# A change to a kernel

A Trainium2 kernel in Tile. Each change is traced through the code before it is run; then its result is given, and at the end why.

## The inputs

From the reference program:

~~~python
kernel_name = 'mk_xattn_seq_d1_seqx_r2_879c67'
_drawn_inputs = setup_inputs
def setup_inputs(seed: int=0):
    np.random.seed(seed)
    _w = jnp.asarray
    def _rec_inputs():
        import jax
        import jax.numpy as jnp
        _rk = jax.random.key(seed)
        x = 7.22e-05 + 1 * jax.random.normal(jax.random.fold_in(_rk, 1), (32, 256, 1024), jnp.float32)
        _lenS = 256 - jax.random.randint(jax.random.fold_in(_rk, 7), (32,), 0, max(1, 256 // 4) + 1, jnp.int32)
        _lenS2 = 256 - jax.random.randint(jax.random.fold_in(_rk, 8), (32,), 0, max(1, 256 // 4) + 1, jnp.int32)
        _ctx_2048P = jax.random.normal(jax.random.fold_in(_rk, 11), (32, 16, 1024), jnp.float32)
        _ctx_2048c = jax.random.dirichlet(jax.random.fold_in(_rk, 511), 0.3 * jnp.ones((16,), jnp.float32), (32, 256))
        _ctx_2048t = jnp.einsum('bsk,bkd->bsd', _ctx_2048c, _ctx_2048P)
        _ctx_2048t = _ctx_2048t * jax.lax.rsqrt(jnp.mean(jnp.square(_ctx_2048t)) + 1e-12) * 0.953939
        ctx_2048 = 4.13588e-05 + 0.999923 * (_ctx_2048t + 0.3 * jax.random.normal(jax.random.fold_in(_rk, 611), (32, 256, 1024), jnp.float32))
        return (x, ctx_2048)
    x, ctx_2048 = _rec_inputs()
    def _L0_xattn_setup():
        import jax, jax.numpy as jnp
        import numpy as np
        B, C, N = (8, 256, 1024)
        key = jax.random.key(seed)
        ks = jax.random.split(key, 7)
        s = 1.0 / np.sqrt(C)
        return {'x': jax.random.normal(ks[0], (B, C, N), dtype=jnp.float32), 'y': jax.random.normal(ks[1], (B, C, N), dtype=jnp.float32), 'w_qk': jax.random.normal(ks[2], (C, C), dtype=jnp.float32) * s, 'w_v': jax.random.normal(ks[3], (C, C), dtype=jnp.float32) * s, 'b_v': jax.random.normal(ks[4], (C,), dtype=jnp.float32) * s, 'w_t': jax.random.normal(ks[5], (C, C), dtype=jnp.float32) * s, 'b_t': jax.random.normal(ks[6], (C,), dtype=jnp.float32) * s}
    _L0_xattn_all = _L0_xattn_setup()
    _L0_xattn_in = {k: v for k, v in _L0_xattn_all.items() if k in ('w_qk', 'w_v', 'b_v', 'w_t', 'b_t')}
    del _L0_xattn_all
    return {'x': x, 'ctx_2048': ctx_2048, 'L0_xattn_w_qk': _L0_xattn_in['w_qk'], 'L0_xattn_w_v': _L0_xattn_in['w_v'], 'L0_xattn_b_v': _L0_xattn_in['b_v'], 'L0_xattn_w_t': _L0_xattn_in['w_t'], 'L0_xattn_b_t': _L0_xattn_in['b_t']}
def setup_inputs(seed=0):
    import zlib
    import numpy as np
    out = dict(_drawn_inputs(seed))
    spreads = {}
    factors = {}
    for name, (base, spread) in spreads.items():
        noise = np.random.default_rng([zlib.crc32(name.encode()), seed]).standard_normal(out[name].shape)
        drawn = base * np.exp(spread * noise) if base else spread * noise
        out[name] = jnp.asarray(drawn.astype(out[name].dtype))
    for name, factor in factors.items():
        out[name] = (out[name] * factor).astype(out[name].dtype)
    return out
~~~

## The kernel

This version passes the check below.

~~~python
from contextlib import ExitStack, nullcontext
import concourse.bass as bass
import concourse.tile as tile
from concourse import mybir
from concourse.bass import ts
from concourse.masks import make_identity
from concourse._compat import with_exitstack
F32 = mybir.dt.float32
F32R = mybir.dt.float32r
AF = mybir.ActivationFunctionType
ALU = mybir.AluOpType
AX = mybir.AxisListType
@with_exitstack
def kernel_body(
    ctx: ExitStack,
    tc: tile.TileContext,
    x: bass.AP,
    y: bass.AP,
    w_qk: bass.AP,
    w_v: bass.AP,
    b_v: bass.AP,
    w_t: bass.AP,
    b_t: bass.AP,
    out: bass.AP,
):
    nc = tc.nc
    B, C, N = x.shape
    P = 128
    KC = C // P
    NT = N // P
    MB = 512
    MH = N // MB
    HT = NT // 2
    EPS = 1e-7
    G32 = 32
    NG = P // G32
    NB = N // G32
    UP = 4096.0
    FORMS = 3
    HIGH, LOW, REST = range(FORMS)
    ORDER = (HIGH, REST, LOW)
    const = ctx.enter_context(tc.tile_pool(name="const", bufs=1))
    ps_m = ctx.enter_context(tc.tile_pool(name="ps_m", bufs=1, space=bass.MemoryType.PSUM))
    one = ctx.enter_context(tc.tile_pool(name="one", bufs=1))
    yp = ctx.enter_context(tc.tile_pool(name="yp", bufs=3))
    ep = ctx.enter_context(tc.tile_pool(name="ep", bufs=3))
    rawp = ctx.enter_context(tc.tile_pool(name="rawp", bufs=4))
    sp = ctx.enter_context(tc.tile_pool(name="sp", bufs=4))
    class InOrder:
        def __init__(self, engine):
            self.engine = engine
            self.last = None
        def __getattr__(self, name):
            def call(*args, **kwargs):
                behind = nullcontext() if self.last is None else tc.issue_after(self.last.ins)
                with behind:
                    self.last = getattr(self.engine, name)(*args, **kwargs)
                return self.last
            return call
    pe, dve, act, pool = (InOrder(g) for g in (nc.tensor, nc.vector, nc.scalar, nc.gpsimd))
    load = nc.sync.dma_start
    banks = ps_m.tile([P, 8, MB], F32, name="banks")
    def pair(j):
        return banks[:, 2 * j : 2 * j + 2]
    def flat(p):
        return p.rearrange("p h m -> p (h m)")
    def value(v):
        return v.bitcast(F32)
    def accumulate(into, from_):
        return pool.dma_start(into, from_, accum_op=ALU.add)
    stage = one.tile([P, KC, N], F32, tag="z", name="stage")
    def two(j):
        return stage.rearrange("p k n -> p (k n)")[:, 2 * j * C : 2 * (j + 1) * C].rearrange(
            "p (k c) -> p k c", k=KC
        )
    wqk, wv, wt = two(0), two(1), two(2)
    ident = two(3)[:, 0, :P]
    bt = two(3)[:, 0, P : P + KC].rearrange("p (k o) -> p k o", o=1)
    bv = two(3)[:, 1]
    for k, start in enumerate((load, act.dma_start)):
        start(wqk[:, k], w_qk[ts(k, P)])
    def raw(name):
        return rawp.tile([P, N], F32, tag="raw", name=name)
    def raw_x(name, b, k, by=load):
        to = raw(f"{name}_{b}_{k}")
        by(to, x[b, ts(k, P)])
        return to
    def y_half(b, half):
        return y[b].rearrange("(k p) n -> p k n", p=P)[:, :, ts(half, MB)]
    x0 = [raw_x("x", 0, k) for k in range(KC)]
    load(wt, w_t.rearrange("(k p) c -> p k c", p=P))
    few = const.tile([P, P], F32, name="few")
    dve.memset(few, 0.0)
    parts = const.tile([P, NB, NG + 1], F32, name="parts")
    dve.memset(parts[:, :, NG], EPS)
    sc = const.tile([P, NB, 1], F32, name="sc")
    ubias = const.tile([P, KC, 1], F32, name="ubias")
    xbias = const.tile([P, KC, 1], F32, name="xbias")
    for _ in range(5):
        pe.matmul(banks[:, 7, :P], few, few, start=True, stop=True)
    make_identity(nc, ident)
    work = one.tile([P, 4, KC * C], F32, tag="xe", name="work")
    def area(j):
        return work[:, j].rearrange("p (k c) -> p k c", k=KC)
    class Weights:
        def __init__(self, name, p, by, d):
            self.forms = const.tile([P, FORMS, KC, C], F32R, name=name)
            self.p, self.by, self.d = p, by, d
            self.h, self.l, self.r = (self.forms[:, j] for j in range(FORMS))
        def high(self, at=slice(0, KC)):
            act.mul(self.h[:, at], self.p[:, at], self.by)
        def minus_high(self):
            dve.scalar_tensor_tensor(self.d, self.p, self.by, value(self.h), ALU.mult, ALU.subtract)
        def low(self):
            act.mul(self.l, self.d, UP)
        def rest(self):
            dve.scalar_tensor_tensor(self.r, self.p, self.by, value(self.l), ALU.mult, ALU.subtract)
    def matmul(into, lhs, rhs, start, stop):
        pe.matmul(into, lhs, rhs, start=start, stop=stop, skip_group_check=True)
    class Queries:
        def __init__(self, q):
            self.b, self.half = divmod(q, MH)
            self.from_ = raw(f"y_{self.b}_{self.half}").rearrange("p (k n) -> p k n", k=KC)
            load(self.from_, y_half(self.b, self.half))
        def high(self):
            self.f = yp.tile([P, FORMS, KC, MB], F32R, tag="yf", name=f"yf_{self.b}_{self.half}")
            act.copy(self.f[:, HIGH], self.from_)
        def minus(self):
            act.mul(self.f[:, REST], value(self.f[:, HIGH]), -1.0)
        def rest(self):
            accumulate(self.f[:, REST], y_half(self.b, self.half))
        def scaled(self):
            act.mul(self.f[:, LOW], value(self.f[:, HIGH]), 1.0 / UP)
        def low(self):
            accumulate(value(self.f[:, LOW]), value(self.f[:, REST]))
    class Right:
        def __init__(self, p, forms):
            self.p = flat(p)
            self.forms = forms
        def high(self):
            act.mul(self.forms[0], self.p, 1.0 / UP)
        def low(self):
            dve.scalar_tensor_tensor(
                self.forms[1], value(self.forms[0]), -UP, self.p, ALU.mult, ALU.add
            )
        def rest(self):
            dve.scalar_tensor_tensor(
                self.forms[2], self.p, 1.0 / UP, value(self.forms[1]), ALU.mult, ALU.subtract
            )
    class Batch:
        def __init__(self, b):
            self.b = b
            self.at = b % 2
            self.row, self.ef, self.uf = {}, {}, []
        def load_x(self):
            self.xr = [raw_x("x", self.b, k) for k in range(KC)]
        def x_high(self, k):
            if k == 0:
                self.xf = one.tile([P, FORMS, KC, N], F32R, tag="xf", name=f"xf_{self.b}")
            act.copy(self.xf[:, HIGH, k], self.xr[k])
        def x_rest(self, k):
            pool.tensor_tensor(
                self.xf[:, REST, k], self.xr[k], value(self.xf[:, HIGH, k]), ALU.subtract
            )
        def x_scaled(self, k):
            act.mul(self.xf[:, LOW, k], value(self.xf[:, HIGH, k]), 1.0 / UP)
        def x_low(self, k):
            accumulate(value(self.xf[:, LOW, k]), value(self.xf[:, REST, k]))
        def channels(self, p, w, i):
            for h in range(MH):
                for j in ORDER:
                    for k in range(KC):
                        matmul(
                            p[:, h],
                            w[:, j, k, ts(i, P)],
                            self.xf[:, j, k, ts(h, MB)],
                            j == ORDER[0] and k == 0,
                            j == ORDER[-1] and k == KC - 1,
                        )
        def keys(self, i):
            if i == 0:
                self.gf = one.tile([P, FORMS, KC, N], F32R, tag="gf", name=f"gf_{self.b}")
            p = pair((self.at + i) % 2)
            self.channels(p, gw.forms, i)
            return Right(p, [self.gf[:, j, i] for j in range(FORMS)])
        def first_keys(self, j, k):
            if not hasattr(self, "gf"):
                self.gf = one.tile([P, FORMS, KC, N], F32R, tag="gf", name=f"gf_{self.b}")
            for i in range(KC):
                for h in range(MH):
                    matmul(
                        pair(i)[:, h],
                        gw.forms[:, j, k, ts(i, P)],
                        self.xf[:, j, k, ts(h, MB)],
                        j == ORDER[0] and k == 0,
                        j == ORDER[-1] and k == KC - 1,
                    )
            return [Right(pair(i), [self.gf[:, f, i] for f in range(FORMS)]) for i in range(KC)]
        def values(self, q):
            p = pair(2 if q else 3 if self.b == 0 else self.at)
            for t in range(HT):
                for j in ORDER:
                    for k in range(KC):
                        matmul(
                            p[:, t // 2, ts(t % 2, C)],
                            self.xf[:, j, k, ts(q * HT + t, P)],
                            vw.forms[:, j, k],
                            t % 2 == 0 and j == ORDER[0] and k == 0,
                            j == ORDER[-1] and k == KC - 1,
                        )
            u = one.tile([P, FORMS, HT * C], F32R, tag=f"uf{q}", name=f"uf_{self.b}_{q}")
            self.uf.append(u)
            return Right(p, [u[:, j] for j in range(FORMS)])
        def straight(self, c, to=3):
            self.channels(pair(to), tw, c)
            self.x_from = pair(to)
        def straight_out(self, c, halves=None):
            if not hasattr(self, "xe"):
                self.xe = one.tile([P, KC, N], F32, tag="xe", name=f"xe_{self.b}")
            at = slice(0, MH) if halves is None else halves
            act.activation(
                self.xe[:, c].rearrange("p (h m) -> p h m", h=MH)[:, at],
                self.x_from[:, at],
                AF.Identity,
                bias=xbias[:, c],
                scale=1.0,
            )
        def place(self, n):
            return pair((self.at + 1 + n) % 2)
        def energy(self, n, halves=range(MH)):
            p = self.place(n)
            yf = ys[self.b * MH + n // HT].f
            for h in halves:
                for j in ORDER:
                    for k in range(KC):
                        matmul(
                            p[:, h],
                            yf[:, j, k, ts(n % HT, P)],
                            self.gf[:, j, k, ts(h, MB)],
                            j == ORDER[0] and k == 0,
                            j == ORDER[-1] and k == KC - 1,
                        )
        def lowest(self, n):
            low = sp.tile([P, 1], F32, tag="nm", name=f"nm_{self.b}_{n}")
            dve.tensor_reduce(low, flat(self.place(n)), AX.X, ALU.min)
            self.row[n] = low
        def exp(self, n):
            rs = sp.tile([P, 1], F32, tag="rs", name=f"rs_{self.b}_{n}")
            p = flat(self.place(n))
            act.activation(p, p, AF.Exp, bias=self.row[n], scale=-1.0, accum_out=rs)
            self.row[n] = rs
        def recip(self, n):
            ri = sp.tile([P, 1], F32, tag="ri", name=f"ri_{self.b}_{n}")
            dve.reciprocal(ri, self.row[n])
            self.row[n] = ri
        def high(self, n, h):
            if n not in self.ef:
                self.ef[n] = ep.tile([P, FORMS, N], F32R, tag="ef", name=f"ef_{self.b}_{n}")
            act.mul(self.ef[n][:, HIGH, ts(h, MB)], self.place(n)[:, h], self.row[n])
        def rest(self, n, h):
            f = self.ef[n][:, :, ts(h, MB)]
            dve.scalar_tensor_tensor(
                f[:, REST], self.place(n)[:, h], self.row[n], value(f[:, HIGH]), ALU.mult, ALU.subtract
            )
        def scaled(self, n):
            act.mul(self.ef[n][:, LOW], value(self.ef[n][:, HIGH]), 1.0 / UP)
        def low(self, n):
            f = self.ef[n]
            pool.tensor_tensor(f[:, LOW], value(f[:, LOW]), value(f[:, REST]), ALU.add)
        def share(self, n, halves=range(MH)):
            p, ri = self.place(n), self.row[n]
            if n == 0:
                self.acc = one.tile([P, N], F32, tag="acc", name=f"acc_{self.b}")
            for h in halves:
                a = self.acc[:, ts(h, MB)]
                if n == 0:
                    dve.tensor_scalar(a, p[:, h], ri, None, ALU.mult)
                else:
                    dve.scalar_tensor_tensor(a, p[:, h], ri, a, ALU.mult, ALU.add)
        def forms(self, n):
            for h in range(MH):
                self.high(n, h)
                self.rest(n, h)
            self.scaled(n)
            self.low(n)
        def attention(self, n, parts=None):
            u = self.uf[n // HT][:, :, ts(n % HT, C)]
            for c, h in parts or [(c, h) for c in range(KC) for h in range(MH)]:
                for j in ORDER:
                    matmul(
                        pair(2 + c)[:, h],
                        u[:, j, ts(c, P)],
                        self.ef[n][:, j, ts(h, MB)],
                        n == 0 and j == ORDER[0],
                        n == NT - 1 and j == ORDER[-1],
                    )
        def columns(self):
            dve.tensor_reduce(
                parts[:, :, 0],
                self.acc.rearrange("p (j r) -> p j r", r=G32),
                AX.X,
                ALU.add,
                apply_transpose=True,
            )
        def inverse(self):
            def moved(out_, in_):
                dve.tensor_reduce(out_, in_.unsqueeze(2), AX.X, ALU.add)
            s = sc[:, :, 0]
            for a in range(1, NG):
                moved(parts[:G32, :, a], parts[ts(a, G32), :, 0])
            dve.tensor_reduce(s[:G32], parts[:G32], AX.X, ALU.add)
            dve.reciprocal(s[:G32], s[:G32])
            moved(s[G32 : 2 * G32], s[:G32])
            moved(s[2 * G32 :], s[: 2 * G32])
            rc = one.tile([P, NB, G32], F32, tag="rc", name=f"rc_{self.b}")
            self.rc = rc.rearrange("p j r -> p (j r)")
            dve.transpose(self.rc, sc.to_broadcast([P, NB, G32]))
        def divided(self, c):
            if c == 0:
                self.z = one.tile([P, KC, N], F32, tag="z", name=f"z_{self.b}")
            dve.scalar_tensor_tensor(
                self.z[:, c], flat(pair(2 + c)), ubias[:, c], self.rc, ALU.add, ALU.mult
            )
        def joined(self, c):
            pool.tensor_tensor(self.z[:, c], self.z[:, c], self.xe[:, c], ALU.add)
        def relu(self, c):
            act.activation(self.z[:, c], self.z[:, c], AF.Relu)
        def load_out(self):
            self.xo = [raw_x("xo", self.b, c) for c in range(KC)]
        def put(self, c):
            pool.tensor_tensor(self.z[:, c], self.z[:, c], self.xo[c], ALU.add)
            load(out[self.b, ts(c, P)], self.z[:, c])
        def end_sum(self, c):
            pool.tensor_tensor(self.xo[c], self.xo[c], self.xe[:, c], ALU.add)
        def end_least(self, c):
            act.mul(self.xe[:, c], self.xe[:, c], -1.0)
        def finish(self, c, h):
            if c == 0 and h == 0:
                self.z = one.tile([P, KC, N], F32, tag="z", name=f"z_{self.b}")
            at = ts(h, MB)
            p, zh, xh = pair(2 + c)[:, h], self.z[:, c, at], self.xo[c][:, at]
            final = (c, h) == (KC - 1, MH - 1)
            dve.scalar_tensor_tensor(p, p, ubias[:, c], self.rc[:, at], ALU.add, ALU.mult)
            dve.tensor_tensor(zh, p, self.xe[:, c, at], ALU.max)
            (dve if final else pool).tensor_tensor(zh, zh, xh, ALU.add)
            load(out[self.b, ts(c, P), at], zh)
    def square(into, left, right):
        for i in range(KC):
            for k in range(KC):
                matmul(
                    into[:, i, :C], left[:, k, ts(i, P)], right[:, k], k == 0, k == KC - 1
                )
    ys = {}
    cur = Batch(0)
    load(wv, w_v.rearrange("(k p) c -> p k c", p=P))
    ys[0] = Queries(0)
    load(bv, b_v.rearrange("(o c) -> o c", o=1).to_broadcast([P, C]))
    ys[1] = Queries(1)
    load(bt, b_t.rearrange("(k p o) -> p k o", p=P, o=1))
    square(pair(2), wqk, wqk)
    cur.xf = one.tile([P, FORMS, KC, N], F32R, tag="xf", name="xf_0")
    cur.xr = x0
    xh, xl, xd = (cur.xf[:, j] for j in (HIGH, LOW, REST))
    def x_rest(k):
        dve.tensor_tensor(xd[:, k], x0[k], value(xh[:, k]), ALU.subtract)
    def x_low(k):
        dve.scalar_tensor_tensor(
            xl[:, k], value(xh[:, k]), 1.0 / UP, value(xd[:, k]), ALU.mult, ALU.add
        )
    gw = Weights("gw", pair(2)[:, :, :C], -UP, area(0))
    dve.tensor_copy(xh[:, 0], x0[0])
    x_rest(0)
    for k in range(KC):
        gw.high(ts(k, 1))
    act.copy(xh[:, 1], x0[1])
    gw.minus_high()
    cur.first_keys(HIGH, 0)
    gw.low()
    x_rest(1)
    gw.rest()
    for i in range(KC):
        for k in range(KC):
            pe.transpose(banks[:, 6, i * C + k * P : i * C + (k + 1) * P], wt[:, k, ts(i, P)], ident)
    wtT = one.tile([P, N], F32, tag="acc", name="wtT")[:, : KC * C]
    act.copy(wtT, banks[:, 6])
    cur.first_keys(HIGH, 1)
    x_low(0)
    square(pair(3), wv, wtT.rearrange("p (k c) -> p k c", k=KC))
    cur.first_keys(REST, 0)
    vw = Weights("vw", pair(3)[:, :, :C], -UP, area(1))
    vw.high()
    cur.first_keys(REST, 1)
    x_low(1)
    vw.minus_high()
    product = area(3)
    dve.tensor_tensor(product, wt, bv.unsqueeze(1).to_broadcast([P, KC, C]), ALU.mult)
    vw.low()
    vw.rest()
    wtb = sp.tile([P, KC], F32, tag="wtb", name="wtb")
    dve.tensor_reduce(wtb, product, AX.X, ALU.add)
    dve.tensor_scalar(ubias[:, :, 0], wtb, EPS, None, ALU.mult)
    dve.tensor_tensor(xbias[:, :, 0], bt[:, :, 0], wtb, ALU.subtract)
    y0 = ys[0]
    y0.high()
    cur.first_keys(LOW, 0)
    k0, k1 = cur.first_keys(LOW, 1)
    pool.tensor_tensor(y0.f[:, REST], y0.from_, value(y0.f[:, HIGH]), ALU.subtract)
    k1.high()
    k1.low()
    k0.high()
    k1.rest()
    k0.low()
    k0.rest()
    y0.scaled()
    pool.tensor_tensor(y0.f[:, LOW], value(y0.f[:, LOW]), value(y0.f[:, REST]), ALU.add)
    tw = const.tile([P, FORMS, KC, C], F32R, name="tw")
    th, tl, td = (tw[:, j].rearrange("p k c -> p (k c)") for j in range(FORMS))
    wd = work[:, 2]
    ys[2] = Queries(2)
    first_order = [(1, 0), (1, 1), (0, 0), (0, 1)]
    last = None
    for b in range(B - 1):
        nxt = Batch(b + 1)
        if b == 0:
            v0 = cur.values(0)
            v0.high()
            v1 = cur.values(1)
            v0.low()
            v0.rest()
            act.copy(th, wtT)
            pool.tensor_tensor(wd, wtT, value(th), ALU.subtract)
            ys[1].high()
            v1.high()
            act.mul(tl, wd, UP)
            pool.tensor_tensor(td, wtT, value(tl), ALU.subtract)
            cur.energy(0)
            cur.lowest(0)
            v1.low()
            ys[1].minus()
            ys[1].rest()
            cur.exp(0)
            cur.energy(1)
            cur.recip(0)
            v1.rest()
            cur.forms(0)
            ys[1].scaled()
            ys[1].low()
            cur.lowest(1)
            cur.share(0)
            cur.straight(0)
            cur.exp(1)
            cur.straight_out(0)
            cur.recip(1)
            cur.straight(1, 2)
            for h in range(MH):
                cur.high(1, h)
                cur.rest(1, h)
            cur.straight_out(1)
            cur.scaled(1)
            cur.low(1)
        else:
            v0 = cur.values(0)
            v0.high()
            cur.energy(0)
            cur.lowest(0)
            v0.low()
            v1 = cur.values(1)
            cur.exp(0)
            cur.recip(0)
            v1.high()
            v0.rest()
            cur.forms(0)
            cur.straight(0)
            cur.straight_out(0)
            last.relu(0)
            last.load_out()
            last.put(0)
            cur.share(0)
            v1.low()
            cur.energy(1)
            cur.lowest(1)
            v1.rest()
            cur.exp(1)
            cur.recip(1)
            cur.straight(1)
            cur.straight_out(1, ts(0, 1))
            for h in range(MH):
                cur.high(1, h)
                cur.rest(1, h)
            cur.straight_out(1, ts(1, 1))
            cur.scaled(1)
            cur.low(1)
        nxt.load_x()
        cur.energy(2)
        cur.share(1)
        for n in range(2, NT):
            if n > 2:
                cur.energy(n)
            cur.lowest(n)
            if n > 2:
                cur.share(n - 1)
            cur.exp(n)
            cur.recip(n)
            cur.forms(n)
            cur.attention(n - 2, first_order if b + n == 2 else None)
            if n == 2:
                nxt.x_high(0)
                nxt.x_rest(0)
            elif n == 3:
                nxt.x_high(1)
                nxt.x_rest(1)
                nxt.x_scaled(0)
            elif n == 4:
                nxt.x_scaled(1)
                nxt.x_low(0)
                nxt.x_low(1)
            if last and n == 5:
                last.relu(1)
                last.put(1)
            elif n == 5:
                ys[2].high()
                ys[2].minus()
                ys[2].rest()
            elif n == 6 and not last:
                ys[2].scaled()
                ys[2].low()
        k0 = nxt.keys(0)
        cur.share(NT - 1)
        k0.high()
        k0.low()
        k0.rest()
        cur.columns()
        cur.inverse()
        cur.attention(NT - 2)
        later = [q for q in (2 * b + 3, 2 * b + 4) if q < B * MH]
        k1 = nxt.keys(1)
        for q in later:
            ys[q] = Queries(q)
            ys[q].high()
            ys[q].minus()
            if q == later[0]:
                k1.high()
            ys[q].rest()
            ys[q].scaled()
        k1.low()
        k1.rest()
        cur.attention(NT - 1)
        for c in range(KC):
            cur.divided(c)
            cur.joined(c)
        for q in later:
            ys[q].low()
        last, cur = cur, nxt
    units = [(n, c, h) for n in range(NT - 2) for c in range(KC) for h in range(MH)]
    def attend(count):
        for _ in range(count):
            n, c, h = units.pop(0)
            cur.attention(n, [(c, h)])
    v0 = cur.values(0)
    v0.high()
    cur.energy(0)
    cur.lowest(0)
    v0.low()
    v1 = cur.values(1)
    cur.exp(0)
    cur.recip(0)
    v1.high()
    v0.rest()
    cur.forms(0)
    cur.straight(0)
    cur.straight_out(0)
    last.relu(0)
    last.load_out()
    last.put(0)
    cur.share(0)
    v1.low()
    cur.energy(1)
    cur.lowest(1)
    v1.rest()
    cur.straight(1)
    cur.energy(2)
    cur.exp(1)
    cur.straight_out(1, ts(0, 1))
    cur.recip(1)
    more_ef = one.tile([P, KC, FORMS, N], F32R, tag="xf", name="more_ef")
    for n in (3, 4):
        cur.ef[n] = more_ef[:, n - 3]
    for n in range(1, NT):
        if n > 1:
            cur.exp(n)
            cur.recip(n)
        cur.high(n, 0)
        cur.share(n, [1])
        cur.rest(n, 0)
        if n == 1:
            cur.straight_out(1, ts(1, 1))
        if n + 1 < NT:
            cur.lowest(n + 1)
        cur.high(n, 1)
        cur.share(n, [0])
        cur.rest(n, 1)
        if n + 2 < NT:
            cur.energy(n + 2)
            attend(3)
        cur.scaled(n)
        cur.low(n)
        if n == 2:
            last.relu(1)
            last.put(1)
            cur.load_out()
        elif n == 4:
            cur.end_sum(0)
        elif n == 5:
            cur.end_sum(1)
    attend(len(units))
    cur.columns()
    cur.inverse()
    for c in range(KC):
        cur.end_least(c)
    for c in range(KC):
        for h in range(MH):
            for n in (NT - 2, NT - 1):
                cur.attention(n, [(c, h)])
            cur.finish(c, h)
_INS = [
    "x", "ctx_2048", "L0_xattn_w_qk", "L0_xattn_w_v", "L0_xattn_b_v", "L0_xattn_w_t", "L0_xattn_b_t",
]
_OUTS = [((32, 256, 1024), "float32")]
def kernel(**inputs):
    import numpy as _np
    import concourse.bacc as _bacc
    import concourse.tile as _tile
    from concourse import mybir as _mybir
    from concourse.bass_utils import run_bass_kernel_spmd as _run
    nc = _bacc.Bacc("TRN2", target_bir_lowering=False, num_devices=1)
    arrays, args = {}, []
    for name in _INS:
        a = _np.ascontiguousarray(inputs[name])
        arrays[f"in_{name}_dram"] = a
        args.append(nc.dram_tensor(f"in_{name}_dram", a.shape, _mybir.dt.from_np(a.dtype), kind="ExternalInput").ap())
    for i, (shape, dtype) in enumerate(_OUTS):
        dt = _mybir.dt.from_np(_np.dtype(dtype))
        args.append(nc.dram_tensor(f"out_{i}_dram", shape, dt, kind="ExternalOutput").ap())
    with _tile.TileContext(nc) as tc:
        kernel_body(tc, *args)
    r = _run(nc, [arrays], core_ids=[0])
    got = tuple(r.results[0][f"out_{i}_dram"] for i in range(len(_OUTS)))
    return got[0]
~~~

## The check

Each version is built for the chip and then run in the instruction-level simulator with its race detector on. The run must end, and the outputs must be finite and agree with the reference within bounds. A version can fail by a data race, a semaphore race, a deadlock, NaN or inf, wrong values, a read of memory that it has not written, or a refusal by the build. The simulator fills memory that was never written with NaN and refuses most reads of bytes that still belong to an earlier tile. Tile gives a tile its slot at its first write; tiles of one tag take their slots in the order in which the code first writes them, while other ready work may be reordered; a deadlock over slots is found when the kernel is built. The race detector takes semaphore waits and drains, with what follows from them, as order. Queue order serves between TensorE's matmuls and transposes, except in the row-tile case below; on another engine it does not order a compute instruction's write after an earlier compute instruction's read, whatever the distance. It also counts as data races, when nothing orders them, two engines on one PSUM bank and 32-partition quadrant, reads included; two matmuls from different row tiles of one tiling mode into one bank and quadrant; and two Pool instructions in which different Q7 cores both read or both write the same 16 partitions, the cores being counted from each operand's start partition. A wait on an engine's compute instruction covers its earlier compute instructions. Most reads of SBUF or PSUM bytes last written under another tensor's name are refused, padding included.

## Change 1, to the kernel above

~~~diff
--- before.py
+++ after.py
@@ -91,6 +91,8 @@
     load(wt, w_t.rearrange("(k p) c -> p k c", p=P))
     few = const.tile([P, P], F32, name="few")
     dve.memset(few, 0.0)
+    eps = const.tile([P, NB], F32, name="eps")
+    dve.memset(eps, EPS / NG)
     parts = const.tile([P, NB, NG + 1], F32, name="parts")
     dve.memset(parts[:, :, NG], EPS)
     sc = const.tile([P, NB, 1], F32, name="sc")
@@ -264,8 +266,8 @@
             )
         def scaled(self, n):
             act.mul(self.ef[n][:, LOW], value(self.ef[n][:, HIGH]), 1.0 / UP)
-        def low(self, n):
-            f = self.ef[n]
+        def low(self, n, at=slice(0, None)):
+            f = self.ef[n][:, :, at]
             pool.tensor_tensor(f[:, LOW], value(f[:, LOW]), value(f[:, REST]), ALU.add)
         def share(self, n, halves=range(MH)):
             p, ri = self.place(n), self.row[n]
@@ -312,9 +314,19 @@
             dve.reciprocal(s[:G32], s[:G32])
             moved(s[G32 : 2 * G32], s[:G32])
             moved(s[2 * G32 :], s[: 2 * G32])
+            self.turned()
+        def turned(self):
             rc = one.tile([P, NB, G32], F32, tag="rc", name=f"rc_{self.b}")
             self.rc = rc.rearrange("p j r -> p (j r)")
             dve.transpose(self.rc, sc.to_broadcast([P, NB, G32]))
+        def group_sums(self, into, of, start):
+            pe.matmul(into, few, of, start=start, stop=not start, skip_group_check=True)
+        def end_inverse(self):
+            into = self.place(NT - 2)[:, 0, :NB]
+            self.group_sums(into, eps, True)
+            self.group_sums(into, parts[:, :, 0], False)
+            dve.reciprocal(sc[:, :, 0], into)
+            self.turned()
         def divided(self, c):
             if c == 0:
                 self.z = one.tile([P, KC, N], F32, tag="z", name=f"z_{self.b}")
@@ -330,20 +342,40 @@
         def put(self, c):
             pool.tensor_tensor(self.z[:, c], self.z[:, c], self.xo[c], ALU.add)
             load(out[self.b, ts(c, P)], self.z[:, c])
-        def end_sum(self, c):
-            pool.tensor_tensor(self.xo[c], self.xo[c], self.xe[:, c], ALU.add)
-        def end_least(self, c):
-            act.mul(self.xe[:, c], self.xe[:, c], -1.0)
-        def finish(self, c, h):
-            if c == 0 and h == 0:
-                self.z = one.tile([P, KC, N], F32, tag="z", name=f"z_{self.b}")
+        def end_sum(self, c, at=slice(0, None)):
+            xo = self.xo[c][:, at]
+            pool.tensor_tensor(xo, xo, self.xe[:, c, at], ALU.add)
+        def end_least(self, c, at=slice(0, None)):
+            act.mul(self.xe[:, c, at], self.xe[:, c, at], -1.0)
+        def piece(self, c, h):
             at = ts(h, MB)
-            p, zh, xh = pair(2 + c)[:, h], self.z[:, c, at], self.xo[c][:, at]
-            final = (c, h) == (KC - 1, MH - 1)
-            dve.scalar_tensor_tensor(p, p, ubias[:, c], self.rc[:, at], ALU.add, ALU.mult)
-            dve.tensor_tensor(zh, p, self.xe[:, c, at], ALU.max)
-            (dve if final else pool).tensor_tensor(zh, zh, xh, ALU.add)
-            load(out[self.b, ts(c, P), at], zh)
+            return pair(2 + c)[:, h], self.z[:, c, at], self.xe[:, c, at], self.xo[c][:, at]
+        def divide(self, c, h, to):
+            dve.scalar_tensor_tensor(
+                to, pair(2 + c)[:, h], ubias[:, c], self.rc[:, ts(h, MB)], ALU.add, ALU.mult
+            )
+        def finish(self, c, h, last=False):
+            p, zh, least, xh = self.piece(c, h)
+            self.divide(c, h, p)
+            dve.tensor_tensor(zh, p, least, ALU.max)
+            (dve if last else pool).tensor_tensor(zh, zh, xh, ALU.add)
+            load(out[self.b, ts(c, P), ts(h, MB)], zh)
+        def open_first(self, c, h):
+            self.z = one.tile([P, KC, N], F32, tag="z", name=f"z_{self.b}")
+            p, zh, xe, xh = self.piece(c, h)
+            self.divide(c, h, zh)
+            pool.tensor_tensor(zh, zh, xe, ALU.add)
+            act.activation(zh, zh, AF.Relu)
+        def close_first(self, c, h):
+            p, zh, xe, xh = self.piece(c, h)
+            pool.tensor_tensor(zh, zh, xh, ALU.add)
+            load(out[self.b, ts(c, P), ts(h, MB)], zh)
+    def gather_groups():
+        dve.tensor_reduce(few[:, :G32], ident.rearrange("p (a r) -> p r a", r=G32), AX.X, ALU.add)
+        dve.tensor_copy(
+            few[:, G32:].rearrange("p (a r) -> p a r", r=G32),
+            few[:, :G32].unsqueeze(1).to_broadcast([P, NG - 1, G32]),
+        )
     def square(into, left, right):
         for i in range(KC):
             for k in range(KC):
@@ -503,6 +535,8 @@
             cur.recip(n)
             cur.forms(n)
             cur.attention(n - 2, first_order if b + n == 2 else None)
+            if b == 1 and n == 4:
+                gather_groups()
             if n == 2:
                 nxt.x_high(0)
                 nxt.x_rest(0)
@@ -598,7 +632,11 @@
             cur.lowest(n + 1)
         cur.high(n, 1)
         cur.share(n, [0])
+        if n == NT - 1:
+            break
         cur.rest(n, 1)
+        if n == 1:
+            attend(3)
         if n + 2 < NT:
             cur.energy(n + 2)
             attend(3)
@@ -609,19 +647,33 @@
             last.put(1)
             cur.load_out()
         elif n == 4:
-            cur.end_sum(0)
+            cur.end_sum(0, ts(1, MB))
         elif n == 5:
             cur.end_sum(1)
+    n = NT - 1
+    half = rawp.tile([P, MB], F32, tag="raw", name="half")
+    act.mul(half, cur.place(n)[:, 1], cur.row[n])
+    cur.scaled(n)
+    cur.end_least(0, ts(1, MB))
+    cur.end_least(1)
+    cur.low(n, ts(0, MB))
+    f = cur.ef[n][:, :, ts(1, MB)]
+    pool.tensor_tensor(f[:, REST], half, value(f[:, HIGH]), ALU.subtract)
+    cur.low(n, ts(1, MB))
     attend(len(units))
     cur.columns()
-    cur.inverse()
+    def end_attention(c, h):
+        for n in (NT - 2, NT - 1):
+            cur.attention(n, [(c, h)])
+    end_attention(0, 0)
+    cur.end_inverse()
+    cur.open_first(0, 0)
+    end_attention(1, 0)
+    cur.finish(1, 0)
+    cur.close_first(0, 0)
     for c in range(KC):
-        cur.end_least(c)
-    for c in range(KC):
-        for h in range(MH):
-            for n in (NT - 2, NT - 1):
-                cur.attention(n, [(c, h)])
-            cur.finish(c, h)
+        end_attention(c, 1)
+        cur.finish(c, 1, c == KC - 1)
 _INS = [
     "x", "ctx_2048", "L0_xattn_w_qk", "L0_xattn_w_v", "L0_xattn_b_v", "L0_xattn_w_t", "L0_xattn_b_t",
 ]
~~~

### Trace

**1. Hunks, in order.**
- New const tile `eps` [P, NB] = [128, 32], filled with EPS/NG.
- `low(n, at)` takes a column slice.
- `inverse` ends in `turned()`; new `group_sums` and `end_inverse` run two matmuls with `few` into `place(NT - 2)[:, 0, :NB]`.
- `end_sum` and `end_least` take slices; `finish` is split, with `open_first` and `close_first` beside it.
- `gather_groups` writes `few` from `ident` on the vector engine.
- The main loop calls it at `b == 1 and n == 4`.
- Tail: a `break` at n = 7, an extra `attend(3)` at n = 1, a narrower `end_sum(0)`, a new `half` tile (tag "raw"), and a reordered end.

**2. `eps`, `few` and the sums.** `few` stays const and is zero until `gather_groups`. Its first 32 columns become the sum over a of ident[p, 32a + r], which is 1 where p % 32 = r; the copy repeats that in the other three groups. The product with `parts[:, :, 0]` then adds the four groups for each residue, and repeats the sum on all partitions. The `eps` product adds 4 · EPS/4 = EPS. The first matmul starts the group and the second adds to the same columns, so the bits are set when it arrives. All operands are fp32 in SBUF and the output is 32 columns of one bank. The arithmetic holds, given that `ident` can be read.

**3. Bank of `end_inverse`.** B = 32, so the last batch has b = 31 and at = 1. `place(6)` is pair((1+1+6) % 2) = pair(0), and `place(7)` is pair(1). The last reads of `place(6)` are rest(6, 1) and the shares of n = 6; the matmul overwrites bank 0 afterwards and Tile orders the same-bank pair. The attention groups are in pairs 2 and 3, so their bits are not cleared. This place closes.

**4. `ident` at b = 1.** Who still owns those bytes? `ident = two(3)[:, 0, :P]`, and `two` slices `stage`, which is `one.tile([P, KC, N], F32, tag="z", name="stage")`. Pool `one` has bufs=1, so tag "z" has a single slot. The next tile of that tag is `z_0`, made in `divided(0)`: `self.z = one.tile([P, KC, N], F32, tag="z", name=f"z_{self.b}")`. It is first written by the `dve.scalar_tensor_tensor` just below, at the end of the pass b = 0.

Before the change, the last accessors of `stage` were the weight work before the loop: the transposes with `ident`, the `square` of `wv` with `wtT`, `product` from `wt` and `bv`, `xbias` from `bt`. All come before z_0, so the slot is free in time.

After the change, `gather_groups` reads `ident` in pass b = 1 at n = 4:
`dve.tensor_reduce(few[:, :G32], ident.rearrange("p (a r) -> p r a", r=G32), AX.X, ALU.add)`.
A tile is released after all its accessors, so `stage` keeps the slot until this reduce has run. `z_0` needs that same slot for its first write.

**5. Can the scheduler move the reduce ahead of z_0?** `dve` is an `InOrder` wrapper: every call runs under `tc.issue_after(self.last.ins)`. The chain on the vector engine runs from `divided(0)` of batch 0 through divided(1), then all the vector work of batch 1, up to the reduce. So the reduce must issue after the first write of z_0, and that write must wait for the slot that the reduce holds. This is a cycle with no way out: no second buffer, no other tag, no reordering allowed. `few` and `ident` give no escape, because `ident` is only a view of `stage`.

A data path says the same: the reduce in pass 1 comes after `cur.recip(4)` and `cur.forms(4)` of batch 1, which stand behind `divided` of batch 0 in the chain. The cycle is over a slot, so it is met at the build.

**6. The extra `attend(3)` at n = 1.** Units run (n, c, h) with four per n. At n = 1 the added `attend(3)` takes units 0 to 2, all of n = 0. Then `cur.energy(3)` and the old `attend(3)` take units 3 to 5: (0,1,1), (1,0,0), (1,0,1). `attention(1)` loops over ORDER = HIGH, REST, LOW and reads `self.ef[1][:, j, ...]`. HIGH and REST of n = 1 are written by then. LOW is written by `cur.scaled(n)` and `cur.low(n)`, which stand after the `attend(3)`. So the matmul reads LOW of ef_31_1 before any write of it. Before the change, units 0 to 2 went at n = 1 and 3 to 5 at n = 2, when LOW of n = 1 existed.

At n = 2 the units are 6 to 8, including (2,0,0), which again reads LOW of `ef[2]` ahead of its write. At n = 3 they are 9 to 11, all of n = 2, and fine. This is a second fault: a read of bytes not written under that tile's name. It is met only when the kernel runs.

**7. End of the loop at n = 7.** `break` comes after high(7,0), share [1], rest(7,0), high(7,1), share [0]. `rest(7,1)` is replaced by `half` = the exponentials of half 1 times the reciprocal, on the scalar engine, and a Pool subtract into REST. `cur.scaled(7)` covers both halves of HIGH, which are written. `cur.low(7, ts(0, MB))` reads LOW and REST of half 0, both written; `low` of half 1 follows the subtract. Pool touches SBUF only here. `half` takes a "raw" slot: one that an earlier load held, whose readers come earlier. No fault shows.

**8. Ending.** `end_least` negates xe half 1 of channel 0 and all of channel 1. `open_first(0,0)` uses xe half 0 unnegated: z = divided + xe, Relu, then + xo. For that half `end_sum(0, ts(1, MB))` left xo plain, so the sum is relu(divided + xe) + x. The others use max(divided, -xe) + (x + xe), which is equal. `self.z` is created in `open_first` before `finish(1,0)` uses it, and each c, h is stored once. Units left for `attend(len(units))` are 24 - 18 = 6, with n = 4 and 5, already written. The algebra holds.

**9. Weighing.** Two faults stand. The slot cycle between `stage` and z_0 is fixed by tag "z" with one buffer and by the in-order vector chain, so it holds on every schedule and is found while the kernel is built. The early LOW read of step 6 could only be met in a run that this build does not reach. The forecast is a deadlock over the slot of tag "z".

Verdict before the run: it deadlocks (chance of passing: 2 in 100).

### Result

The version deadlocked.

~~~text
DeadlockException: Deadlock detected!
Tile z_0_667 (needed by I-668, InstTensorScalarPtr from kernel.py::57) is waiting for a slot of tag 'z' of pool 'one' (bufs=1); all of that tag's slots are held by stage_77.
Tile y_2_1_1122 (needed by I-1123, InstDMACopy from kernel.py::126) is waiting for a slot of tag 'raw' of pool 'rawp' (bufs=4); all of that tag's slots are held by x_2_0_818, x_2_1_820, xo_0_0_768, xo_0_1_770.
If the tiles on a line above must be live at the same time, raise bufs= for their tag or give some of them another tag.
  line 696, in kernel: with _tile.TileContext(nc) as tc:
~~~

## Trying a fix

Steps 4 and 5 found it: `z_0_667` waits for tag 'z' (bufs=1), held by `stage_77` for `gather_groups`; `y_2_1_1122` waits behind it for 'raw'. The gather must run before `divided(0)` of batch 0. Step 6's early LOW reads need at most four units at n = 1.

~~~diff
--- before.py
+++ after.py
@@ -536,5 +536,5 @@
             cur.forms(n)
             cur.attention(n - 2, first_order if b + n == 2 else None)
-            if b == 1 and n == 4:
+            if b == 0 and n == 4:
                 gather_groups()
             if n == 2:
@@ -640,5 +640,5 @@
         if n + 2 < NT:
             cur.energy(n + 2)
-            attend(3)
+            attend(1 if n == 1 else 3)
         cur.scaled(n)
         cur.low(n)
~~~

At b = 0, `ident` is read while `stage` owns its bytes, and nothing later reads them, so `z_0` gets the slot. The tail takes units 0 to 3 at n = 1, 4 to 6 at n = 2 and 7 to 9 at n = 3, each with LOW written earlier; eight remain, of n = 4 and 5. The remaining risk is the new tail, unrun so far: its fp32 sums, the `half` slot and the bank reuse all appear sound. Chance of passing: 88 in 100.

The patched version passed the check.

The run confirms that the patched version builds and agrees with the reference; it was not run on a chip. The patch cures the slot fault and keeps every part of the change, moving the gather one pass earlier. It gives up two attention units at n = 1, leaving 8 of 24 for the end, not 6. By the slot rule the gather could stand anywhere after `make_identity` and before `divided(0)` of batch 0. The unit-count edit was not tested alone.

## Why change 1 failed

The rule comes from the code and the message: one slot, freed only after its tile's last accessor, while `issue_after` fixes the order on the vector engine. In the kernel before the change no line read `ident` after the weight setup, so `stage` was released in time.

The units follow a second rule, from the code and not run alone: an attention unit of n may be issued only after `low(n)`. The old loop kept to that order.

On a chip. The build stops while the instructions are being ordered, so no program exists and nothing reaches a chip.

The trace in hindsight. Steps 4 and 5 decided it, and the message confirms both the holder and the waiter. The "data path" in step 5 is misnamed: the reduce shares no data with `cur.recip(4)` or `cur.forms(4)`, and what that sentence describes is the same issue chain.

Step 6's second fault holds by the code but was never met in a run, since the build stopped before it and the patched version no longer has it: four units at n = 1 and three at each of n = 2 to 5 make 16. The pass of the patched version bears out steps 2, 3, 7 and 8, which the first result had left untested, apart from step 8's six remaining units: that count belongs to the unpatched change, and the patched version leaves eight.

To carry over. When a change adds a late read of a setup tile or of a view into one, find that tile's tag and `bufs`, and check that the read can run before the first write of the next tile that needs that slot, given any issue order forced on the engine.
